# A change to a kernel

A Trainium2 kernel in raw Bass. Each change is traced through the code before it is run; then its result is given, and at the end why.

## The inputs

From the reference program:

~~~python
kernel_name = 'mk_metaformer_d2_conv_nchw1024_r4_6d2b71'
~~~

The reference program's inputs, by name, type and shape:

~~~text
x: float32 [16, 256, 16, 16]
L0_conv_conv_w: float32 [8, 8]
L0_conv_conv_b: float32 [8]
L0_conv_gn_w: float32 [8]
L0_conv_gn_b: float32 [8]
L0_ffn_gate_w: float32 [8, 256]
L0_ffn_w1: float32 [8, 512, 256]
L0_ffn_w2: float32 [8, 256, 512]
L0_ffn_w3: float32 [8, 512, 256]
L1_conv_weight: float32 [256, 256]
L1_conv_bias: float32 [256, 1]
L1_ffn_gate_w: float32 [256, 8]
L1_ffn_gate_b: float32 [8]
L1_ffn_w1: float32 [8, 256, 1024]
L1_ffn_b1: float32 [8, 1024]
L1_ffn_w2: float32 [8, 1024, 256]
L1_ffn_b2: float32 [8, 256]
~~~

## The kernel

This version passes the check below. Parts that the changes do not touch are left out, as marked.

~~~python
from contextlib import ExitStack
import concourse.bass as bass
from concourse import mybir
ALU = mybir.AluOpType
ACT = mybir.ActivationFunctionType
AX = mybir.AxisListType
F32 = mybir.dt.float32
F16 = mybir.dt.float16
I32 = mybir.dt.int32
U32 = mybir.dt.uint32
P = 128
NB, C, HW = 16, 256, 16
L = HW * HW
# ... lines 14 to 17 left out
CG = 8
NG = P // CG
E = 8
FH = (512, 1024)
TILE = 256
TILES = (2 * NB * L + E * TILE) // TILE
GROUPS = TILES * TILE // P
XSCALE = 1024.0
BIG = 2.0 ** 14
def bass_metaformer(nc, x, conv_w, conv_b, gn_w, gn_b, gate0, w1, w2, w3, weight, bias,
                    gate1, gate1_b, v1, b1, v2, b2, out):
    ctx = ExitStack()
    with ctx:
# ... lines 31 to 41 left out
        yb = bank[6]
        misc = bank[7]
        tok = sb("tok", [P, NT, C])
        region = sb("region", [P, 8192])
        wreg = sb("wreg", [P, 32768])
        line = region[:, 0:2048].rearrange("p (r k b l) -> p r k b l", r=2, k=KC, b=NB)
        sig = region[:, 2048:4096].rearrange("p (r k b l) -> p r k b l", r=2, k=KC, b=NB)
        fold = region[:, 4096:6144].rearrange("p (b n) -> p b n", b=NB)
        rows = region[:, :].bitcast(F16).rearrange("p (t c) -> p t c", t=NT)
        rows_bits = region[:, :].bitcast(U32).rearrange("p (t c) -> p t c", t=NT)
        gate_act = region[:, 0:2048].rearrange("p (h n) -> p h n", h=4)
        hid_hi = region[:, 2048:3072].bitcast(F16).rearrange("p (c n) -> p c n", n=TILE)
        hid_lo = region[:, 3072:4096].bitcast(F16).rearrange("p (c n) -> p c n", n=TILE)
        hid = region[:, 6144:7168].rearrange("p (h n) -> p h n", h=2)
        LAG = 4
        b2_all = region[:, 5648:7696].rearrange("p (e c) -> p e c", e=E)
        x_rows = region[:, 4096:5136].bitcast(F16).rearrange("p (j g c) -> p j g c", j=2, g=2)
        x_bits = region[:, 4096:5136].bitcast(U32).rearrange("p (j g c) -> p j g c", j=2, g=2)
        x_weights = region[:, 4096:5136].rearrange("p (j g c) -> p j g c", j=2, g=2)[:, :, :, C:C + 2]
        y_pair = region[:, 1024:2048].rearrange("p (j g c) -> p j g c", j=2, g=2)
        y_rows = region[:, 5136:5648].rearrange("p (g c) -> p g c", g=2)
        choice = region[:, 7696:7696 + 2 * GROUPS + 4].rearrange("p (n k) -> p n k", k=2)
        weighed = region[:, 7864:7872].rearrange("p (j g k) -> p j g k", j=2, g=2)
        weights = region[:, 7872:7880].rearrange("p (j g) -> p j g", j=4)
        factors_y = region[:, 7880:7888].rearrange("p (j g) -> p j g", j=4)
        g = wreg[:, 0:8192].rearrange("p (k n) -> p k n", k=KC)
        gated = wreg[:, 8192:24576].rearrange("p (r k n) -> p r k n", r=2, k=KC)
        x_in = wreg[:, 16384:24576].rearrange("p (b k n) -> p b k n", b=NB, k=KC)
        w1_s = wreg[:, 0:8192].bitcast(F16).rearrange("p (e k s n) -> p e k s n", e=E, k=KC, s=2)
        w3_s = wreg[:, 8192:16384].bitcast(F16).rearrange("p (e k s n) -> p e k s n", e=E, k=KC, s=2)
# ... lines 72 to 77 stand in the diff
        chunk_in = wreg[:, 24576:30720].rearrange("p (j n) -> p j n", j=SLOTS)
        v_s = wreg[:, 0:8192].bitcast(F16).rearrange("p (j q m s n) -> p j q m s n", j=2, q=4, m=2, s=2)
        mix = region[:, 5120:6144].rearrange("p (j r k n) -> p j r k n", j=2, r=2, k=KC)
        sig_mix = region[:, 6144:7168].rearrange("p (j k n) -> p j k n", j=2, k=KC)
        own = iter((region[:, a:b] for a, b in [(7168 + 64 * n, 7232 + 64 * n) for n in range(7)]))
        four = lambda v: v.rearrange("p (r k b) -> p r k b", r=2, k=KC)
        coef, a_gn, b_gn, soft, shift = (four(next(own)) for _ in range(5))
        ends = next(own)[:, 0:KC * NB].rearrange("p (k b) -> p k b", k=KC)
        soft_in = next(own)
        soft_t = region[0:64, 7616:7872].rearrange("p (a n) -> p a n", a=2)
        soft_s = region[0:64, 7872:7904].rearrange("p (a n) -> p a n", a=2)
        in_group = region[:, 7904:8032]
        conv_bd = region[:, 8032:8160]
        columns = sb("columns", [P, 4, UT * C])
        xn = columns[:, 0:2].rearrange("p j (a c) -> p j a c", a=UT)
        xt = columns[:, 2:4].rearrange("p j (k n) -> p j k n", k=KC)
        RING = 4
        ident = sb("ident", [P, P])
        ident16 = sb("ident16", [P, P], F16)
        ones16 = sb("ones16", [P, 2], F16)
        small8 = region[0:CG, 8176:8176 + CG + 3]
        repeat8 = region[0:CG, 5120:5120 + P]
        small = region[:, 8160:8160 + CG + 5]
        st_lg = sb("st_lg", [P, NT * 10])
        st = st_lg[:, 0:NT * 6].rearrange("p (t s) -> p t s", s=6)
        tmp = st_lg[:, NT * 6:].rearrange("p (q t) -> p q t", q=4)
        logits = st_lg[:, 0:NT * E].rearrange("p (t e) -> p t e", e=E)
        st_gn = xt[:, 0].rearrange("p k n -> p (k n)")[:, 0:384].rearrange("p (n s) -> p n s", s=6)
        x_cols = columns[:].rearrange("p j n -> p (j n)").bitcast(F16).rearrange(
            "p (j r s k n) -> p j r s k n", j=RING, r=2, s=2, k=KC)
        conv1_nat = wreg[:, 30720:31232].rearrange("p (q i) -> p q i", q=KC)
        gate1_raw = wreg[:, 31232:31232 + KC * E].rearrange("p (k e) -> p k e", k=KC)
        bias_cols, part_of_c = wreg[:, 31248:31250], wreg[:, 31264:31264 + P]
        row_sums, row_means = wreg[:, 31392:31394], wreg[:, 31394:31396]
        logits1 = wreg[:, 8192:8192 + NT * E].rearrange("p (t e) -> p t e", e=E)
        rstd1 = wreg[:, 8448:8448 + NT]
        gate_parts = wreg[:, 8512:8512 + NT * 2 * E].rearrange("p (t e) -> p t e", e=2 * E)
        xn1 = wreg[:, 9216:13312].rearrange("p (i j a c) -> p i j a c", i=4, j=2, a=UT)
# ... lines 116 to 139 left out
        bounds = sb("bounds", [P, E + 1], I32)
# ... lines 141 to 143 left out
        bias_rows = routed
        now = region[:, 7888:7896].bitcast(U32).rearrange("p (b g m) -> p b g m", b=2, g=2)
        first_rows = region[:, 7896:7902].bitcast(U32)
        count16 = sb("count16", [P, P], F16)
        lane = sb("lane", [P, 4])
        pair_word = wreg[:, 32704:32704 + 2 * NT]
        pair_halves = pair_word.bitcast(F16).rearrange("p (s v) -> p s v", v=2)
        b1_t = sb("b1_t", [P, E, 8])
        norms = wreg[:, 32256:32256 + 4 * E].rearrange("p (q m) -> p q m", m=2)
        own1 = iter(wreg[:, 32320 + 24 * n:32344 + 24 * n] for n in range(6))
        by_expert = lambda name: [sb(name, [P, E, 3]), next(own1).rearrange("p (e m) -> p e m", m=3)]
        peak, peak_all, pw, inv, scl = (by_expert(name) for name in ("peak", "peak_all", "pw", "inv", "scl"))
        fac = [sb("fac", [P, 3, E]), next(own1).rearrange("p (m e) -> p m e", m=3)]
# ... lines 157 to 177 left out
        def pairs(eng, body, first=0):
            body(first)
            with eng.Fori(first + 1, HB) as i:
# ... lines 181 to 193 left out
        scratch = wreg[:, 32256:32768]
        nat_loaded, nat_turned, nat_copied, bias_loaded = sem("nat_loaded"), sem("nat_turned"), sem("nat_copied"), sem("bias_loaded")
# ... lines 196 to 211 left out
        part_hi, part_lo, v_hi, v_lo, rest_hi = sem("part_hi"), sem("part_lo"), sem("v_hi"), sem("v_lo"), sem("rest_hi")
# ... lines 213 to 216 left out
        w_scale, w_turned, w_hi, w_lo = two("w_scale"), sem("w_turned"), sem("w_hi"), sem("w_lo")
# ... lines 218 to 220 left out
        z_ready, silu_done, hid_ready, hi_ready, lo_ready = two("z_ready"), two("silu_done"), sem("hid_ready"), two("hi_ready"), two("lo_ready")
        y_ready, y_copied, y_free, y_put = two("y_ready"), two("y_copied"), sem("y_free"), sem2("y_put")
# ... lines 223 to 237 left out
        def load_raw(eng, e):
            raw = raw_v[e % 3]
            for k in range(KC):
                eng.dma_start(raw[:, 2 * k:2 * k + 2, 0], v1[e, k * P:(k + 1) * P].rearrange("p (h n) -> p h n", h=2)
                              ).then_inc(raw_loaded[e % 3], 16)
            for c in range(2):
                eng.dma_start(raw[:, :, 1, c * C:(c + 1) * C], v2[e].rearrange("(q c p) d -> p q c d", c=2, p=P)[:, :, c]
                              ).then_inc(raw_loaded[e % 3], 16)
# ... lines 246 to 251 left out
        def halves_in_loop(e, edges):
            tiles = edges[e + 1] - edges[e]
# ... lines 254 to 257 left out
        @block.sync
        def _(sp):
            for q in range(4):
                sp.dma_start(x_in[:, 4 * q:4 * q + 4].rearrange("p b k n -> p (b k) n"),
                             x[4 * q:4 * q + 4].rearrange("b (k p) l -> p (b k) l", p=P)).then_inc(x_loaded[q], 16)
            sp.dma_start(conv1_nat, weight.rearrange("(q p) i -> p q i", p=P)).then_inc(nat_loaded, 16)
            sp.dma_start(gate0_nat, gate0).then_inc(nat_loaded, 16)
            sp.dma_start(b1_nat, b1.rearrange("e (c n) -> (e c) n", n=P)).then_inc(nat_loaded, 16)
            sp.dma_start(small8[:, 0:CG], conv_w.rearrange("o i -> i o"), allow_slow_non_contiguous=True).then_inc(params, 16)
            for c, v in enumerate((conv_b, gn_w, gn_b)):
                sp.dma_start(small8[:, CG + c:CG + c + 1], v.rearrange("(c a) -> c a", a=1)).then_inc(params, 16)
            sp.dma_start(gate1_raw, gate1.rearrange("(k p) e -> p k e", p=P)).then_inc(gates_loaded, 16)
            sp.dma_start(bias_cols, bias.rearrange("(k p) a -> p (k a)", p=P), allow_slow_non_contiguous=True).then_inc(gates_loaded, 16)
            def load_stage0(e, j, loaded):
                for m, w in enumerate((w1, w3)):
                    sp.dma_start(stage0[:, j, m].rearrange("p (c d) -> p c d", c=4),
                                 w[bass.ds(e, 1)].rearrange("a (c p) d -> p (a c) d", p=P)).then_inc(loaded[j], 16)
                sp.dma_start(stage0[:, j, 2].rearrange("p (c h) -> p c h", c=KC),
                             w2[bass.ds(e, 1)].rearrange("a (c p) h -> p (a c) h", p=P)).then_inc(loaded[j], 16)
            def store_rows(f, i):
                for j in range(2):
                    sp.wait_ge(rows_ready[j], HB * f + i + 1)
                at = bass.ds(i * 4 * P, 4 * P)
                sp.dma_start(rows_x[f][at, 0:C].rearrange("(t p) c -> p t c", p=P),
                             rows_bits[:, bass.ds(4 * i, 4), :]).then_inc(rows_stored[f], 16)
            def store_tokens(f, i):
                at = bass.ds(i * 4 * P, 4 * P)
                sp.dma_start(rows_y[f][at].rearrange("(t p) c -> p t c", p=P),
                             tok[:, bass.ds(4 * i, 4), :]).then_inc(rows_stored[f], 16)
            def store_spare(f):
# ... lines 288 to 293 stand in the diff
                                 ).then_inc(tok_loaded[f][i % 4], 16)
            for n in range(CHUNKS):
                free(sp, summed, n - SLOTS + 1)
                load_chunk(sp, n)
            sp.wait_ge(summed, CHUNKS)
            for e in range(2):
                load_stage0(e, e, stage_loaded)
            for e in range(E):
                store_rows(0, e)
                if e + 2 < E:
                    sp.wait_ge(w_turned, 6 * e + 6)
                    load_stage0(e + 2, e % 2, stage_loaded)
            for i in range(HB):
                store_tokens(0, i)
            store_spare(0)
            def turn_rows(f, n):
                for r in range(2):
                    free(sp, xc_ready[r][f], 16 * n)
# ... lines 312 to 317 stand in the diff
                    turn_rows(f, n)
# ... lines 319 to 335 stand in the diff
            with sp.Fori(0, HB) as i:
                store_rows(1, i)
                store_tokens(1, i)
            store_spare(1)
            total = turn_tiles(1)
            for r in range(2):
                sp.wait_ge(xc_ready[r][1], 16 * total + 32)
            sp.wait_ge(y_free, total // 2 * 64 + 48)
            load_tokens(1)
        CONSTS = 22
        @block.gpsimd
        def _(pool):
            ones, wide_i = scratch[:, 0:P], scratch[:, 2 * P:3 * P].bitcast(I32)
            nc.gpsimd.memset(ones, 1.0).then_inc(consts, 1)
            nc.gpsimd.memset(ident[:], 0.0).then_inc(consts, 1)
            nc.gpsimd.memset(scratch[:, P:2 * P], 0.0).then_inc(consts, 1)
            nc.gpsimd.memset(ones16[:], 1.0).then_inc(consts, 1)
            nc.gpsimd.iota(int_e[:, 0, :], [[-1, E]], base=E, channel_multiplier=0).then_inc(consts, 1)
            nc.gpsimd.iota(wide_i, [[1, P]], base=0, channel_multiplier=0).then_inc(consts, 1)
            nc.gpsimd.iota(int_e[:, 1, 0:1], [[0, 1]], base=0, channel_multiplier=1).then_inc(consts, 1)
            nc.gpsimd.iota(int_e[:, 1, 1:3], [[P, 2]], base=(2 * NT + 1) * P, channel_multiplier=1).then_inc(consts, 1)
            ids_i = scratch[:, 3 * P:3 * P + 2 * NT].bitcast(I32)
            nc.gpsimd.iota(ids_i, [[1, 2 * NT]], base=1, channel_multiplier=0).then_inc(consts, 1)
            nc.gpsimd.memset(lane[:, 3:4], 1.0).then_inc(consts, 1)
            pool.wait_ge(consts, 10)
            nc.gpsimd.tensor_copy(pair_halves[:, :, 0], int_e[:, 1, 0:1].to_broadcast([P, 2 * NT])).then_inc(consts, 1)
            nc.gpsimd.tensor_copy(pair_halves[:, :, 1], ids_i).then_inc(consts, 1)
            nc.gpsimd.tensor_copy(count16[:], wide_i).then_inc(consts, 1)
            nc.gpsimd.tensor_copy(lane[:, 0:3], int_e[:, 1, 0:3]).then_inc(consts, 1)
            nc.gpsimd.affine_select(out=ident[:], in_=ident[:], compare_op=ALU.not_equal, fill=1.0, base=0,
# ... lines 366 to 390 left out
                gate_by_rows(nc.gpsimd, r, k).then_inc(pool_mid, 1)
                pool.wait_ge(pool_mid, n + 1)
                gate_by_columns(nc.gpsimd, r, k).then_inc(gated_by_pool, 1)
            def fetch(f, b, r, row_list):
                nc.gpsimd.indirect_dma_start(x_bits[:, b, r, 0:C + 2], None, rows_x[f],
                                             bass.IndirectOffsetOnAxis(ap=row_list, axis=0)
                                             ).then_inc(xr_loaded[r][f], 16)
            def after(n, waits):
                with pool.Fori(n, n + 1) as m:
                    waits(m)
            def spread_peaks(f):
                nc.gpsimd.partition_all_reduce(peak_all[f][:].rearrange("p e m -> p (e m)"), peak[f][:].rearrange("p e m -> p (e m)"),
                                               P, bass.bass_isa.ReduceOp.max).then_inc(peak_spread[f], 1)
            def feed_experts(f):
                if f == 0:
                    pool.wait_ge(peak_ready, 1)
                    spread_peaks(0)
                    pool.wait_ge(nat_copied, 5)
                    pool.wait_ge(peak1_ready, 1)
                    spread_peaks(1)
                pool.wait_ge(moves_ready[f], 1)
                pool.wait_ge(rows_stored[f], 32 * HB + 16)
                pool.wait_ge(weights_kept[f], 17)
                def first_fetch(n):
                    for r in range(2):
                        free(pool, xr_loaded[r][f], 16 * n)
                        free(pool, xc_ready[r][f], 16 * (n - 1))
                        free(pool, weights_ready[f], n - 1)
                        fetch(f, n % 2, r, first_rows[:, 2 * n + r:2 * n + r + 1])
                later = 2 - 2 * f
# ... lines 421 to 432 stand in the diff
                    for g_ in range(2):
                        nc.gpsimd.indirect_dma_start(rows_y[f], bass.IndirectOffsetOnAxis(ap=now[:, b, g_, 1:2], axis=0),
                                                     (y_pair[:, b], y_rows)[f][:, g_, :], None, compute_op=ALU.add
                                                     ).then_inc((y_put[b], y_free)[f], 16)
                with pool.Fori(0, total // 2) as p:
                    for b in range(2):
                        t = 2 * p + b
                        for r in range(2):
                            pool.wait_ge(xr_loaded[r][f], 16 * t + 48)
                        if f == 0:
                            pool.wait_ge(y_put[b], 32 * p + 16)
                        copy_lists(t, b)
                        def may_fetch(m):
                            pool.wait_ge(lists_copied[f], m + 1)
                            for r in range(2):
                                pool.wait_ge(xc_ready[r][f], 16 * m + 32)
                            pool.wait_ge(weights_ready[f], m + 2)
                        after(t, may_fetch)
                        for r in range(2):
                            fetch(f, 1 - b, r, now[:, b, r, 0:1])
                        after(t, lambda m: pool.wait_ge(y_copied[f], m + 1 + later))
                        put(b)
                half = total // 2
                last = half * 2
                if f == 0:
                    after(half, lambda m: pool.wait_ge(y_put[0], 32 * m + 16))
                copy_lists(last, 0)
                def may_put(m):
                    pool.wait_ge(lists_copied[f], m + 1)
                    if f == 1:
                        pool.wait_ge(y_free, 32 * m + 16)
                after(last, may_put)
                after(total, lambda m: pool.wait_ge(y_copied[f], m + later))
                put(0)
                def all_done(m):
                    for r in range(2):
                        pool.wait_ge(xr_loaded[r][f], 16 * m + 48)
                    if f == 1:
                        pool.wait_ge(y_free, 32 * m + 48)
                after(last, all_done)
                if f == 0:
                    for b in range(2):
                        after(half, lambda m: pool.wait_ge(y_put[b], 32 * m + 48 - 32 * b))
            def add_bias(i):
                pool.wait_ge(stats, NT * 2 + 4 * i + 4 + 16 * (i // 4))
                for j in range(2):
                    pool.wait_ge(xn_turned[j], HB * 2 + i + 1)
                    t = tok[:, 4 * i + 2 * j:4 * i + 2 * j + UT, :]
                    nc.gpsimd.tensor_tensor(t, t, bias_rows[:].unsqueeze(1).to_broadcast([P, UT, C]), ALU.add
                                            ).then_inc(bias_added[j], 1)
            for f in range(2):
                feed_experts(f)
                if f == 0:
                    pool.wait_ge(bias_loaded, 16)
# ... lines 487 to 493 left out
        def _(pe):
# ... lines 495 to 587 left out
            def routing(f):
# ... lines 589 to 609 left out
                with pe.Fori(1, HB - 1) as i:
                    lists(i)
                lists(HB - 1, stop=True)
            def stage_turns(e, first, end):
                j = e % 2
                pe.wait_ge(stage_loaded[j], of_slot(j) + 48 * (e // 2 + 1))
                for q in range(first, end):
                    m, k = divmod(q, 2)
                    to = halves_bank(e, q)
                    free(pe, w_lo, 6 * e + q - 3)
# ... lines 620 to 628 left out
            def up(f, e, h, n):
                ws, b = (w1_s, w3_s) if f == 0 else (v_s,), n % RING
                for c in (2 * h, 2 * h + 1):
# ... lines 632 to 642 left out
                    if f == 0 or c % 2:
                        last.then_inc(z_ready[f], 1)
# ... lines 645 to 669 left out
            def experts(f, edges):
                halves = FH[f] // (2 * P)
                if f == 0:
                    pe.wait_ge(w_lo, 6 * E)
                pe.wait_ge(fac_ready[f], 1)
                for e in range(E):
                    if f == 1:
                        pe.wait_ge(v_lo, 4 + e)
                        if e:
                            with pe.Fori(edges[e], edges[e] + 1) as n:
                                pe.wait_ge(part_lo, n + 1)
                    with pe.Fori(edges[e], edges[e + 1]) as n:
# ... lines 682 to 685 left out
                        if f == 0:
                            of = e - 1 + (n - edges[e] + 63) // 64 if e else e
# ... lines 688 to 692 left out
                if f == 0:
                    with pe.Fori(edges[E], edges[E] + 1) as n:
                        down0(lambda c, s_: w2_s[:, E - 1, c, s_, :], n)
            edge = lambda e: pe.value_load(bounds[0:1, e:e + 1], min_val=0, max_val=TILES)
# ... lines 697 to 732 left out
        def _(act):
# ... lines 734 to 750 left out
            with act.Fori(0, HB) as i:
# ... lines 752 to 756 left out
            def squares(first, end):
                for n in range(first, min(end, CHUNKS)):
# ... lines 759 to 762 left out
            for r in range(2):
                if r == 1:
                    squares(4, 12)
                for k in range(KC):
                    act.wait_ge(gates_psum, r * KC + k + 1)
                    act.activation(sig[:, r, k].rearrange("p b l -> p (b l)"), zb[2 * r + k][:], ACT.Sigmoid,
                                   bias=small[:, CG:CG + 1], scale=(1.0 / HW if r == 0 else 1.0)).then_inc(sig_ready, 1)
# ... lines 770 to 775 left out
            for q in range(KC):
                act.activation(conv1_nat[:, q], conv1_nat[:, q], ACT.Identity, bias=row_means[:, q:q + 1]).then_inc(nat_mid, 1)
# ... lines 778 to 790 left out
            def mix_gates(i):
                for j in range(2):
                    act.wait_ge(mix_psum[j], i + 1)
                    free(act, mix_turned[j], i)
                    for k in range(KC):
                        last = act.activation(sig_mix[:, j, k], zb[j][:, k * L:(k + 1) * L], ACT.Sigmoid,
                                              bias=shift[:, 1, k, bass.ds(2 * i + j, 1)])
# ... lines 798 to 805 left out
            def result_rows(i):
                act.wait_ge(half_normed, i // 4 + 1)
                for j in range(2):
                    if i >= 4:
                        act.wait_ge(rows_ready[j], HB + i - 3)
                    for h in range(UT):
                        t = 4 * i + 2 * j + h
                        last = act.activation(xn1[:, i % 4, j, h, :], tok[:, t, :], ACT.Identity, bias=mean[:, t:t + 1], scale=rstd[:, t:t + 1])
# ... lines 814 to 819 left out
                for j in range(2):
                    to_columns(2, i, j)
            def route(f):
                if f == 0:
                    deviation(1)
                    act.wait_ge(summed, CHUNKS)
                    act.activation(norms.rearrange("p q m -> p (q m)"), norms.rearrange("p q m -> p (q m)"), ACT.Sqrt
                                   ).then_inc(norms_ready, 1)
                    act.wait_ge(w_scale[0], 1)
                def highs(e):
                    for q in range(6):
                        act.wait_ge(w_turned, 6 * e + q + 1)
                        m, k = divmod(q, 2)
                        to = (w1_s, w3_s)[m][:, e, k, 0, :] if m < 2 else w2_s[:, e, 2 * k:2 * k + 2, 0, :]
                        src = halves_bank(e, q)[:] if m < 2 else halves_bank(e, q)[:].rearrange("p (c n) -> p c n", c=2)
                        act.activation(to, src, ACT.Copy, scale=scl[0][:, e, m:m + 1]).then_inc(w_hi, 1)
                def units(i):
                    for j in range(2):
                        act.wait_ge(xn_ready[j], HB + i + 1)
                        act.activation(rows[:, bass.ds(4 * i + 2 * j, UT), 0:C], xn[:, j], ACT.Copy, scale=XSCALE
                                       ).then_inc(rows_hi[j], 1)
                        to_columns(1, i, j)
                if f == 0:
                    for i in range(HB):
                        units(i)
                        highs(i)
                else:
                    result_columns(0)
                    result_columns(1)
                    deviation(2, 0)
# ... lines 850 to 857 stand in the diff
                    deviation(2, 1)
                    for i in range(2):
                        result_columns(6 + i)
                        result_rows(2 + i)
                    deviation(3, 1)
                act.wait_ge(exp_in, 2 * f + 1)
                act.activation(ex, (logits, logits1)[f], ACT.Exp).then_inc(exp_out, 1)
                act.wait_ge(exp_in, 2 * f + 2)
                act.activation(tok_w.rearrange("p t k -> p k t"), top[:, 0:2, :], ACT.Exp).then_inc(exp_out, 1)
                for i in range(4, HB if f == 1 else 4):
                    result_rows(i)
                act.wait_ge(weights_kept[f], 1)
                act.dma_start(rows_x[f].rearrange("(t p) c -> p t c", p=P)[:, :, C:C + 2], tok_w.bitcast(U32)
                              ).then_inc(weights_kept[f], 16)
                def lanes(i):
                    for n, b in enumerate(BY_ACT):
                        if f or not isinstance(i, int):
                            act.wait_ge(lanes_listed, 3 * HB * f + 3 * i + n - 2)
                        act.activation(far_sq[:, n], count16[:], ACT.Square, scale=-1.0,
                                       bias=lane_f[:, b % 2, bass.ds(4 * i + b // 2, 1)]).then_inc(far_known, 1)
                    for n, b in enumerate(BY_ACT):
                        if f or not isinstance(i, int):
                            act.wait_ge(list_taken, 8 * HB * f + 8 * i + b - 7)
                        act.wait_ge(far_known, 3 * HB * f + 3 * i + n + 1)
                        act.activation(hot_lane[:, b], far_sq[:, n], ACT.Relu, scale=-1.0, bias=lane[:, 3:4]).then_inc(lanes_listed, 1)
                act.wait_ge(slots_known, f + 1)
                pairs(act, lanes)
            def part_highs(e, q):
                for m in range(2):
                    last = act.activation(split_part(e, m, 0, q), part(raw_v[e % 3][:, :, m], q), ACT.Copy, scale=scl[1][:, e, m:m + 1])
                return last
            def first_highs(total):
                with act.Fori(total, total + 1) as m:
                    act.wait_ge(z_ready[0], 4 * m)
                act.wait_ge(raw_loaded[0], 64)
                for q in range(4):
                    part_highs(0, q).then_inc(v_hi, 1)
            def loop_highs(e, n, first):
                act.wait_ge(raw_loaded[e % 3], 64 * (e // 3 + 1))
# ... lines 897 to 906 stand in the diff
                act.wait_ge(y_put[0], 32 * (before // 2) + 16)
                act.wait_ge(y_put[1], 32 * (before * 63 // 64 // 2) + 16)
                for g_ in range(2):
                    last = act.activation(y_pair[:, bass.ds((n + 1) % 2, 1), g_, :].rearrange("p a c -> p (a c)"), yb[:, g_ * C:(g_ + 1) * C], ACT.Copy,
                                          scale=factors_y[:, bass.ds((n + 3) % 4, 1), g_:g_ + 1].rearrange("p a b -> p (a b)"))
                last.then_inc(y_copied[0], 1)
# ... lines 913 to 924 stand in the diff
                                for c in (2 * h, 2 * h + 1):
                                    act.wait_ge(z_ready[0], 2 * halves * n + c + 1)
                                    act.activation(gate_act[:, h, (c % 2) * TILE:(c % 2 + 1) * TILE], zb[c][:, 0:TILE], ACT.Silu,
                                                   scale=fac[f][:, 0, e:e + 1]).then_inc(silu_done[f], 1)
                            else:
                                act.wait_ge(z_ready[1], halves * n + h + 1)
                                for c in range(2):
                                    last = act.activation(gate_act[:, h, c * TILE:(c + 1) * TILE], zb[h][:, c * TILE:(c + 1) * TILE],
                                                          ACT.Silu, bias=b1_t[:, e, 2 * h + c:2 * h + c + 1], scale=fac[f][:, 0, e:e + 1])
                                last.then_inc(silu_done[f], 1)
                        if f == 0:
                            result_of_last(n)
                            for c in range(4):
                                act.wait_ge(hid_ready, LAG * n + LAG + c + 1)
                                act.activation(hid_hi[:, c], hid[:, c // 2, (c % 2) * TILE:(c % 2 + 1) * TILE], ACT.Copy
                                               ).then_inc(hi_ready[f], 1)
                        else:
                            if e + 1 < E:
                                loop_highs(e + 1, n, edges[e])
                            act.wait_ge(y_half, n + 1)
                            act.wait_ge(weights_ready[f], n + 1)
                            for g_ in range(2):
# ... lines 947 to 954 stand in the diff
            act.wait_ge(w_scale[1], 1)
            act.wait_ge(w_lo, 6 * E)
            experts(0, edges)
            with act.Fori(edges[E], edges[E] + 1) as m:
                act.wait_ge(factors_y_ready, m)
                result_of_last(m)
            first_highs(edges[E])
            route(1)
            experts(1, [edge(e) for e in range(E + 1)])
            for u in range(NB):
                to = (xt, xn)[u % 4 // 2][:, u % 2].rearrange("p a b -> p (a b)")
                act.wait_ge(fin_turned, u + 1)
                free(act, fin_stored[u % 4], u // 4 * 16)
                act.activation(to, turn[u % 2][:], ACT.Copy).then_inc(fin_copied, 1)
                act.wait_ge(fin_copied, u + 1)
                act.dma_start(out[u:u + 1].rearrange("a (k p) l -> p (a k) l", p=P), to.rearrange("p (k n) -> p k n", k=KC)
                              ).then_inc(fin_stored[u % 4], 16)
            for n in range(4):
                act.wait_ge(fin_stored[n], 16 * NB // 4)
        @block.vector
        def _(dve):
            done = [0]
            def chain(ins):
                done[0] += 1
                ins.then_inc(step, 1)
                dve.wait_ge(step, done[0])
            def deviations(s, count, eps, half=0):
                at = slice(half * (NT // 2), (half + 1) * (NT // 2)) if s in (2, 3) else slice(0, NT)
                a, b = (st[:, at] if s < 4 else st_gn), [tmp[:, q, at] if s < 4 else tmp_gn[:, q, :] for q in range(4)]
                m, v, r = (mean[:, at], var[:, at], (rstd1 if s == 2 else rstd[:])[:, at]) if s < 4 else (mean_gn, var_gn, rstd_gn)
# ... lines 985 to 1013 left out
            with dve.Fori(0, HB) as i:
# ... lines 1015 to 1125 left out
            with dve.Fori(0, HB - 1) as i:
# ... lines 1127 to 1155 left out
            def route(f):
# ... lines 1157 to 1199 left out
                if f == 1:
                    for loaded in y_put:
                        dve.wait_ge(loaded, 16)
# ... lines 1203 to 1247 left out
                chain(dve.memset(bounds[:, 0:1], 0))
                chain(dve.tensor_copy(bounds[:, 1:E + 1], per_e[:, 0, :]))
# ... lines 1250 to 1314 left out
            def first_lows():
                for q in range(4):
                    dve.wait_ge(v_hi, q + 1)
                    part_lows(0, q).then_inc(v_lo, 1)
            def loop_lows(e, n, first):
                dve.wait_ge(part_hi, n + 1)
                part_lows(e, (n - first) % 4).then_inc(part_lo, 1)
            def rest_of(e, edges):
                dve.wait_ge(raw_loaded[e % 3], 64 * (e // 3 + 1))
                if e > 1:
                    with dve.Fori(edges[e - 1], edges[e - 1] + 1) as n:
# ... lines 1326 to 1329 left out
                first = halves_in_loop(e - 1, edges)
                with dve.Fori(first, 8) as j:
# ... lines 1332 to 1335 left out
                with dve.Fori(first, 8) as j:
                    hi, lo = hi_lo(j)
                    dve.scalar_tensor_tensor(lo, part(raw, j), scale(j), hi, ALU.mult, ALU.subtract)
                dve.memset(marks[:, 1:2], 0.0).then_inc(v_lo, 1)
            def lows0(e):
                for q in range(6):
                    m, k = divmod(q, 2)
                    dve.wait_ge(w_hi, 6 * e + q + 1)
                    if m < 2:
                        to, hi = ((w1_s, w3_s)[m][:, e, k, s_, :] for s_ in (1, 0))
                        src = halves_bank(e, q)[:]
                    else:
                        to, hi = (w2_s[:, e, 2 * k:2 * k + 2, s_, :] for s_ in (1, 0))
                        src = halves_bank(e, q)[:].rearrange("p (c n) -> p c n", c=2)
                    dve.scalar_tensor_tensor(to, src, scl[0][:, e, m:m + 1], hi, ALU.mult, ALU.subtract).then_inc(w_lo, 1)
            def factors(f):
                p = [pw[f][:, :, m] for m in range(3)]
                if f == 0:
                    chain(dve.tensor_scalar(fac[f][:, 0], p[0], 2.0 ** -24, None, ALU.mult))
                    chain(dve.tensor_scalar(fac[f][:, 1], inv[f][:, :, 0], 2.0 ** -19, None, ALU.mult))
                    chain(dve.scalar_tensor_tensor(per_e[:, 0], p[0], 2.0 ** -19, p[1], ALU.mult, ALU.mult))
                    last = dve.tensor_tensor(fac[f][:, 2], per_e[:, 0], p[2], ALU.mult)
                else:
                    chain(dve.tensor_scalar(fac[f][:, 0], p[0], 2.0 ** -24, None, ALU.mult))
                    chain(dve.scalar_tensor_tensor(per_e[:, 0], p[2], 2.0 ** -8, p[0], ALU.mult, ALU.max))
                    chain(dve.reciprocal(per_e[:, 1], per_e[:, 0]))
                    chain(dve.tensor_scalar(fac[f][:, 1], per_e[:, 1], 2.0 ** 5, None, ALU.mult))
                    last = dve.scalar_tensor_tensor(fac[f][:, 2], per_e[:, 0], 2.0 ** -19, p[1], ALU.mult, ALU.mult)
                last.then_inc(fac_ready[f], 1)
                dve.wait_ge(fac_ready[f], 1)
            def pick_weights(f, n):
                for r in range(2):
                    dve.wait_ge(xr_loaded[r][f], 16 * n + 16)
                one = lambda v, sides: v[:, bass.ds(n if isinstance(n, int) else n % sides, 1)]
                dve.tensor_tensor(one(weighed, 2), one(x_weights, 2), choice[:, bass.ds(2 * n, 2), :].rearrange("p (j g) k -> p j g k", j=1),
                                  ALU.mult).then_inc(weighed_ready[f], 1)
                dve.wait_ge(weighed_ready[f], n + 1)
# ... lines 1373 to 1380 stand in the diff
                pick_weights(f, 0)
                for e in range(E):
                    if f == 1 and e + 1 < E:
                        rest_of(e + 1, edges)
                    with dve.Fori(edges[e], edges[e + 1]) as n:
                        pick_weights(f, n + 1)
                        if f == 0:
                            dve.wait_ge(weights_ready[f], n + 1)
                            dve.tensor_scalar(factors_y[:, bass.ds(n % 4, 1), :], weights[:, bass.ds(n % 4, 1), :],
                                              fac[f][:, 2, e:e + 1], None, ALU.mult).then_inc(factors_y_ready, 1)
                        for h in range(halves):
                            if f == 1:
                                dve.wait_ge(silu_done[f], halves * n + h + 1)
                            to_hi, to_lo = (v[:, 2 * h:2 * h + 2].rearrange("p c n -> p (c n)") for v in (hid_hi, hid_lo))
                            if f == 0:
                                half = lambda v, c: v[:, (c % 2) * TILE:(c % 2 + 1) * TILE]
                                for c in (2 * h, 2 * h + 1):
                                    dve.wait_ge(silu_done[f], LAG * n + c + 1)
                                    dve.wait_ge(lo_ready[f], LAG * n + c + 1)
                                    dve.scalar_tensor_tensor(half(hid[:, h], c), zb[c][:, TILE:2 * TILE], fac[f][:, 1, e:e + 1],
                                                             half(gate_act[:, h], c), ALU.mult, ALU.mult).then_inc(hid_ready, 1)
                            else:
                                dve.tensor_scalar(to_hi, gate_act[:, h], fac[f][:, 1, e:e + 1], None, ALU.mult
                                                  ).then_inc(hi_ready[f], 1)
                                dve.wait_ge(hi_ready[f], halves * n + h + 1)
                                dve.scalar_tensor_tensor(to_lo, gate_act[:, h], fac[f][:, 1, e:e + 1], to_hi, ALU.mult, ALU.subtract
                                                         ).then_inc(lo_ready[f], 1)
                        if f == 0:
                            for c in range(4):
                                dve.wait_ge(hi_ready[f], LAG * n + LAG + c + 1)
                                dve.tensor_tensor(hid_lo[:, c], half(hid[:, c // 2], c), hid_hi[:, c], ALU.subtract
                                                  ).then_inc(lo_ready[f], 1)
                        if f == 1:
                            if e + 1 < E:
                                loop_lows(e + 1, n, edges[e])
                            dve.wait_ge(y_ready[f], n + 1)
                            dve.wait_ge(y_free, 32 * n + 16)
                            dve.scalar_tensor_tensor(y_rows, yb[:].rearrange("p (g c) -> p g c", g=2), fac[f][:, 2, e:e + 1],
                                                     b2_all[:, e].unsqueeze(1).to_broadcast([P, 2, C]), ALU.mult, ALU.add
                                                     ).then_inc(y_half, 1)
            scales(0)
            factors(0)
            route(0)
            scales(1)
            factors(1)
# ... lines 1426 to 1431 stand in the diff
            experts(1, [edge(e) for e in range(E + 1)])
_INS = ["x", "L0_conv_conv_w", "L0_conv_conv_b", "L0_conv_gn_w", "L0_conv_gn_b", "L0_ffn_gate_w", "L0_ffn_w1",
        "L0_ffn_w2", "L0_ffn_w3", "L1_conv_weight", "L1_conv_bias", "L1_ffn_gate_w", "L1_ffn_gate_b", "L1_ffn_w1",
        "L1_ffn_b1", "L1_ffn_w2", "L1_ffn_b2"]
def kernel(**inputs):
    import numpy as _np
    import concourse.bacc as _bacc
    from concourse import mybir as _mybir
    from concourse.bass_utils import run_bass_kernel_spmd as _run
    nc = _bacc.Bacc("TRN2", target_bir_lowering=False, num_devices=1)
    shape = inputs["x"].shape
    arrays, args = {}, []
    for name in _INS:
        a = _np.ascontiguousarray(inputs[name])
        if name == "x":
            a = a.reshape(NB, C, L)
        arrays[f"in_{name}_dram"] = a
        args.append(nc.dram_tensor(f"in_{name}_dram", a.shape, _mybir.dt.from_np(a.dtype), kind="ExternalInput").ap())
    args.append(nc.dram_tensor("out_dram", (NB, C, L), _mybir.dt.float32, kind="ExternalOutput").ap())
    bass_metaformer(nc, *args)
    r = _run(nc, [arrays], core_ids=[0])
    return r.results[0]["out_dram"].reshape(shape)
~~~

## The check

Each version is built for the chip and then run in the instruction-level simulator with its race detector on. The run must end, and the outputs must be finite and agree with the reference within bounds. A version can fail by a data race, a semaphore race, a deadlock, NaN or inf, wrong values, a read of memory that it has not written, or a refusal by the build. The simulator fills memory that was never written with NaN and refuses most reads of bytes that still belong to an earlier tile.

## Change 1, to the kernel above

~~~diff
--- before.py
+++ after.py
@@ -72,6 +72,7 @@
         w2_s = wreg[:, 16384:24576].bitcast(F16).rearrange("p (e c s n) -> p e c s n", e=E, c=4, s=2)
         stage0 = wreg[:, 24576:30720].rearrange("p (j m n) -> p j m n", j=2, m=3)
         marks = region[:, 7861:7863]
+        spare_column = region[:, 7863:7864]
         raw_at = (24576, 16384, 20480)
         raw_v = [wreg[:, at:at + 4096].rearrange("p (q m n) -> p q m n", q=4, m=2) for at in raw_at]
         CHUNKS0, CHUNKS, SLOTS = 3 * E, 7 * E, 6
@@ -288,6 +289,8 @@
                 sp.dma_start(rows_y[f][NT * P:].rearrange("(t p) c -> p t c", p=P), tok[:, 0:2, :]).then_inc(rows_stored[f], 16)
             def load_tokens(f):
                 for i in range(HB):
+                    if f == 0 and i == 4:
+                        sp.dma_start(bias_rows[:], bias.rearrange("c a -> (c a)").partition_broadcast(P)).then_inc(bias_loaded, 16)
                     if i >= 4:
                         sp.wait_ge(tok_loaded[f][i % 4], 16 + 16 * f)
                     sp.dma_start(tok[:, 4 * i:4 * i + 4, :], rows_y[f][i * 4 * P:(i + 1) * 4 * P].rearrange("(t p) c -> p t c", p=P)
@@ -312,6 +315,10 @@
                     sp.wait_ge(xr_loaded[r][f], 16 * (n + 1))
                     to = x_cols[:, bass.ds(n % RING, 1), r].rearrange("p j s k n -> p (j s k) n")
                     sp.dma_start_transpose(to, x_rows[:, bass.ds(n % 2, 1), r, 0:2 * C].rearrange("p j c -> p (j c)")).then_inc(xc_ready[r][f], 16)
+            def turn_behind(f, first, end):
+                with sp.Fori(first, end) as n:
+                    sp.wait_ge(z_ready[f], 4 * n + 4)
+                    turn_rows(f, n + RING)
             def turn_tiles(f):
                 sp.wait_ge(moves_ready[f], 1)
                 for n in range(2):
@@ -319,17 +326,29 @@
                 total = sp.value_load(bounds[0:1, E:E + 1], min_val=E, max_val=TILES)
                 for n in range(2, RING):
                     turn_rows(f, n)
-                with sp.Fori(0, total + 2 - RING) as n:
-                    sp.wait_ge(z_ready[f], 4 * n + 4)
-                    turn_rows(f, n + RING)
+                if f == 0:
+                    sp.wait_ge(w_lo, 6 * E)
+                    load_raw(sp, 0)
+                    turn_behind(0, 0, total + 2 - RING)
+                else:
+                    sp.wait_ge(v_lo, 4)
+                    load_raw(sp, 3)
+                    edges = [sp.value_load(bounds[0:1, e:e + 1], min_val=0, max_val=TILES) for e in range(5)]
+                    for e in range(4):
+                        turn_behind(1, edges[e], edges[e + 1])
+                        with sp.Fori(edges[e + 1], edges[e + 1] + 1) as n:
+                            sp.wait_ge(part_lo, n + 1)
+                        load_raw(sp, e + 4)
+                    turn_behind(1, edges[4], total + 2 - RING)
                 return total
             total = turn_tiles(0)
             even = total // 2 * 2
             for waited, each, more in ((y_put[0], 16, 48), (y_put[1], 16, 16), (xr_loaded[0][0], 16, 48), (xr_loaded[1][0], 16, 48)):
                 with sp.Fori(even, even + 1) as m:
                     sp.wait_ge(waited, each * m + more)
-            sp.dma_start(bias_rows[:], bias.rearrange("c a -> (c a)").partition_broadcast(P)).then_inc(bias_loaded, 16)
             load_tokens(0)
+            for e in (1, 2):
+                load_raw(sp, e)
             for waited, each, more in ((xc_ready[0][0], 16, 32), (xc_ready[1][0], 16, 32)):
                 with sp.Fori(total, total + 1) as m:
                     sp.wait_ge(waited, each * m + more)
@@ -421,12 +440,12 @@
                 first_fetch(0)
                 total = pool.value_load(bounds[0:1, E:E + 1], min_val=E, max_val=TILES)
                 first_fetch(1)
+                first_fetch(2)
                 if f == 0:
                     for b in range(2):
                         pool.dma_start(gate_b[:, b * 4:b * 4 + 4], gate1_b[b * 4:b * 4 + 4].partition_broadcast(P)).then_inc(y_put[b], 16)
                 else:
                     pool.dma_start(b2_all, b2.partition_broadcast(P)).then_inc(y_free, 16)
-                first_fetch(2)
                 def copy_lists(t, b):
                     nc.gpsimd.tensor_copy(now[:, b], moves[:, bass.ds(2 * t, 2), :]).then_inc(lists_copied[f], 1)
                 def put(b):
@@ -850,8 +869,6 @@
                     for i in range(2, 5):
                         result_columns(i)
                     deviation(3, 0)
-                    for e in (1, 2, 3):
-                        load_raw(act, e)
                     result_columns(5)
                     for i in range(2):
                         result_rows(i)
@@ -897,10 +914,6 @@
                 act.wait_ge(v_lo, 4 + e)
                 act.wait_ge(part_lo, n + 1)
                 part_highs(e, (n - first) % 4).then_inc(part_hi, 1)
-            def next_raw(e, first):
-                with act.Fori(first, first + 1) as n:
-                    act.wait_ge(part_lo, n + 1)
-                load_raw(act, e)
             def result_of_last(n):
                 act.wait_ge(y_ready[0], n + 1)
                 before = n * 63 // 64
@@ -913,12 +926,11 @@
             def experts(f, edges):
                 halves = FH[f] // (2 * P)
                 act.wait_ge(fac_ready[f], 1)
+                act.activation(spare_column, fac[f][:, 0, 0:1], ACT.Silu)
                 if f == 0:
                     act.sem_inc(hi_ready[0], LAG)
                     act.sem_inc(y_copied[0], 1)
                 for e in range(E):
-                    if f == 1 and 0 < e and e + 3 < E:
-                        next_raw(e + 3, edges[e])
                     with act.Fori(edges[e], edges[e + 1]) as n:
                         for h in range(halves):
                             if f == 0:
@@ -947,8 +959,6 @@
                                 last = act.activation(y_rows[:, g_, :], y_rows[:, g_, :], ACT.Copy,
                                                       scale=weights[:, bass.ds(n % 4, 1), g_:g_ + 1].rearrange("p a b -> p (a b)"))
                             last.then_inc(y_copied[f], 1)
-                    if f == 0 and e == 0:
-                        load_raw(act, 0)
             route(0)
             edge = lambda e: act.value_load(bounds[0:1, e:e + 1], min_val=0, max_val=TILES)
             edges = [edge(e) for e in range(E + 1)]
@@ -1373,8 +1383,6 @@
                 dve.tensor_reduce(one(weights, 4), one(weighed, 2), AX.X, ALU.add).then_inc(weights_ready[f], 1)
             def experts(f, edges):
                 halves = FH[f] // (2 * P)
-                for loaded in (y_put, [y_free])[f]:
-                    dve.wait_ge(loaded, 16)
                 if f == 0:
                     dve.sem_inc(hid_ready, LAG)
                     dve.sem_inc(lo_ready[0], LAG)
@@ -1426,6 +1434,8 @@
             edge = lambda e: dve.value_load(bounds[0:1, e:e + 1], min_val=0, max_val=TILES)
             edges = [edge(e) for e in range(E + 1)]
             experts(0, edges)
+            for b in range(2):
+                dve.wait_ge(y_put[b], 16)
             first_lows()
             dve.sem_inc(part_lo, 1)
             route(1)
~~~

### Trace

1. The hunks in order.
- a. New view `spare_column = region[:, 7863:7864]`, one fp32 column between `marks` (7861:7863) and `weighed` (from 7864).
- b. `load_tokens`: the `bias_rows` DMA (`bias_loaded`) moves in, at `f == 0 and i == 4`.
- c. New `turn_behind`, the old loop with bounds as arguments (`z_ready`, `xc_ready`).
- d. `turn_tiles`: SP issues `load_raw` 0 after `w_lo >= 48`, 3 after `v_lo >= 4`, 4 to 7 after `part_lo`; 1 and 2 after `load_tokens(0)`. Touches `raw_v`, `raw_loaded`.
- e. Pool: `first_fetch(2)` moves ahead of the `gate_b` and `b2_all` DMAs.
- f. ACT loses `load_raw` 1, 2, 3 in `route`, and `next_raw`.
- g. ACT `experts`: new Silu into `spare_column`; the `next_raw` call and `load_raw(act, 0)` go.
- h. DVE `experts` loses its opening waits; `y_put >= 16` moves behind `experts(0, edges)`.

2. The slots. `raw_at = (24576, 16384, 20480)`, 4096 words each. Slot 0 (experts 0, 3, 6) lies on `stage0` and `chunk_in`; slot 1 (1, 4, 7) and slot 2 (2, 5) lie on `w2_s` (16384:24576). Each `load_raw` is KC = 256/128 = 2 plus 2 DMAs, 64 counts, matching `64 * (e // 3 + 1)`.

3. Load 0. Is `stage0` free at `w_lo >= 6 * E`? `lows0` raises `w_lo` once per q after `w_hi`, which follows `w_turned`, raised by PE as it turns the stage. At 48 all 48 turns have finished reading. `chunk_in` is closed by the earlier `sp.wait_ge(summed, CHUNKS)`. The readers wait `raw_loaded[0] >= 64` in `first_highs`.

4. Loads 1 and 2 overwrite `w2_s`. The last reader is `down0(... w2_s[:, E - 1 ...], n)` at n = total. SP first waits `y_put[0] >= 16 * even + 48`. With total = 40: 688. The count is 16 (`gate_b`) + 32 × 20 in the loop = 656, plus the final `put(0)` = 688. That put follows `y_copied[0] >= total + 2`. `y_copied[0]` is 1 by `sem_inc`, plus one per `result_of_last(n)` for n = 0..40, so 42 needs n = 40, which waits `y_ready[0] >= 41`. The increment of `y_ready` is left out; its count of total + 1 matches the last `down0`. The write is ordered behind it.

5. Load 3 overwrites slot 0 after `v_lo >= 4`. `first_lows` raises `v_lo` four times, each after `v_hi`, so ACT's and DVE's reads of expert 0's raw data have ended, and `raw_loaded[0]` has been waited at 64 by ACT. `v_lo` passes 4 later through `rest_of`, but those increments come from DVE after the first four. No other increment can meet 4 early.

6. Loads 4 to 7. After `turn_behind(1, edges[e], edges[e + 1])` SP waits `part_lo >= edges[e + 1] + 1` and loads e + 4. The old ACT code at expert e' waited `part_lo >= edges[e'] + 1` and loaded e' + 3 for e' = 1..4; with e' = e + 1 the value and the slot agree. `part_lo` is 1 by `sem_inc` plus one per tile. For edges = 0, 5, 10, ...: value 6 means `loop_lows(1, n)` ran for n = 0..4. `rest_of(1)` precedes those on DVE, and each `loop_lows` waits `part_hi`. So the readers of slot 1 have ended before load 4. With an empty expert the value is met earlier, exactly as in the old wait; total ≥ 32 tiles (2 × 4096 / 256) over 8 experts.

7. Can SP's new wait close a cycle? At the wait for `part_lo >= 6`, SP has turned tiles up to 4 + RING = 8. Tile 4 needs only its own columns, so `part_lo` reaches 6. Pool stalls at most on `xc_ready >= 16 * m + 32` for t = 8, after put(7), and tile 4 needs `y_free` only through put(3). Expert 4's data is first needed in `rest_of(4)` at the start of expert 3. The final range `edges[4]` to `total - 2` is non-empty if experts 4 to 7 hold more than two tiles. `value_load` of `bounds` follows `moves_ready[f]`, as the `total` load does. The register budget for five more values: the Trainium skill does not say.

8. The bias DMA. It is now issued after four token DMAs, still behind the waits on `y_put` and `xr_loaded`. Its reader waits `pool.wait_ge(bias_loaded, 16)`. Own semaphore, single use, closed.

9. The new Silu. It reads `fac[f][:, 0, 0:1]` after `act.wait_ge(fac_ready[f], 1)`; fp32 SBUF in and out is legal for ScalarE. The input is a finite small factor. It writes word 7863 of `region`. Who else uses it? `choice` ends at 7696 + 2 × 80 + 4 = 7860 (TILES = (8192 + 2048)/256 = 40, GROUPS = 80). `soft_t` covers 7616:7872, a first-phase view. `rows` and `rows_bits` cover all of `region`: NT = 32 rows of 256 words... 8192/32 = 256 words a row, so `rows_bits[:, t, :]` is the whole row and word 7863 lies in row 30 (7680:7936), column 183.

10. Who reads row 30? `store_rows(f, 7)` DMAs `rows_bits[:, 28:32, :]` and raises `rows_stored[f]`. For f = 0 it is issued on SP at e = 7 after `rows_ready[j] >= 8`. Its completion is waited only by `pool.wait_ge(rows_stored[f], 32 * HB + 16)` in the printed lines.

11. Does ACT reach the Silu ordered behind that completion? Before `experts(0)` ACT runs `route(0)`, waiting on `exp_in`, `weights_kept`, `slots_known`, `list_taken`, `far_known`, then `w_scale[1]`, `w_lo`, `fac_ready[0]`. `fac_ready[0]` comes from `factors(0)`, before DVE's `route(0)`. `w_scale[1]` depends on Pool's `spread_peaks(1)`, which stands before Pool's `rows_stored` wait. `w_lo >= 48` depends on `load_stage0(7)`, issued at e = 5, before `store_rows(0, 7)`. None of these carries the DMA's completion. The old first ACT write into `region` in `experts` came after `z_ready`, which follows `xc_ready`, `xr_loaded` and Pool's fetch behind `rows_stored`. The new Silu stands ahead of that chain. Parts of DVE's `route` are left out; whether they wait on `rows_stored` is not shown. By the printed lines the write to word 7863 is unordered against the DMA read of rows 28 to 31, for f = 0 and again for f = 1.

12. Pool reorder and DVE waits. `gate_b` is read in `route(1)`, which waits `y_put >= 16`. `b2_all` is read after `y_free >= 32 * n + 16`. With the DMA now behind `first_fetch(2)`, which waits `weights_ready >= 1`, the old opening DVE wait would have deadlocked against `pick_weights(f, 0)`; its removal resolves that. DVE's writes to `weighed` follow `xr_loaded`, hence `rows_stored`. The new `y_put[b] >= 16` after `experts(0)` comes late, when the count has passed 16; Pool waits `32 * p + 16` before each put, so 16 is met first by the `gate_b` DMA alone.

13. Weighing. The moved loads, the bias DMA and the Pool reorder close on printed waits. The Silu into `spare_column` writes a word that `store_rows(0, 7)` reads, with no printed wait between them; that pair exists on every schedule and is met at the start of ACT's `experts(0)`. A semaphore complaint over the late `y_put` wait would come later and is less likely. The forecast is a data race on `region` word 7863.

Verdict before the run: it fails with a data race (chance of passing: 25 in 100).

### Result

The version failed with a data race.

~~~text
RaceCondition: Single-core race (core 0)
WRITE(region) without proper synchronization with prior op READ(region) that updates rows_stored1 to 240, but this WRITE only waited on rows_stored1 >= 0. The prior op is SDMA packets on HWDGE queue of SP (qSPDynamicHW) engines 0,1,2,3,4,5,6,7,8,9,10,11,12,13,14,15 (#219 on engine 0).
Prior Instruction I-462 :  SP DMACopy out=[dt.uint32@rows_x1_set:R[SP_tmp_454][[258, 128], [33024, 4], [1, 256]], R64[SP_bcreg1_lo:SP_bcreg1_hi]] in=[dt.uint32@region_set:R[SP_tmp_460][[8192, 128], [256, 4], [1, 256]], R64[SP_bcreg1_lo:SP_bcreg1_hi]] queue=qSPDynamicHW mode=Copy oob_is_err=True cce_op=AluOpType.bypass single_packet=False ant_dge_precooked=True  update:S[rows_stored1]+=16
Current Instruction I-7623 : ACT Activation wait:S[fac_ready1]>=1 out=[dt.float32@region_set+7863:[[8192, 128], [1, 1]]] in=[dt.float32@wreg_set+32440:[[32768, 128], [1, 1]], 0, 1, 0] func=ActivationFunctionType.Silu 
~~~

## Trying a fix

Step 11 found this fault. ACT's I-7623 writes `region` word 7863 after only `fac_ready1 >= 1`; SP's I-462 is `store_rows(1, 7)`, whose completion makes `rows_stored1` 240, step 10's row-30 read. The spare-column Silu needs Pool's full-total wait, `32 * HB + 16`.

~~~diff
--- before.py
+++ after.py
@@ -927,4 +927,5 @@
                 halves = FH[f] // (2 * P)
                 act.wait_ge(fac_ready[f], 1)
+                act.wait_ge(rows_stored[f], 32 * HB + 16)
                 act.activation(spare_column, fac[f][:, 0, 0:1], ACT.Silu)
                 if f == 0:
~~~

Sixteen row and token stores give 256 and the spare store 16, so 272 counts every store in both phases and leaves no later increment. SP issues each phase's stores without needing ACT's `experts` of the same phase, so no cycle appears. The column stays where it was and no space is added. What remains is a second fault behind this one, in the phase-1 `part_lo` waits and raw loads on SP; the recount in steps 5 to 7 makes that unlikely. Chance of passing: 86 in 100.

The patched version passed the check.

The run bears out the added wait; the patched version was not run on a chip. The patch cures the fault: 272 is the full count of `rows_stored[f]`, so the read of row 30 has ended. It gives up overlap of the early Silu with the last stores for f = 1. The cause's "needs" is too strong: a column outside `region` would also do. No run tested the moved loads alone.

## Why change 1 failed

A write by a compute instruction must be ordered behind the completion of every earlier DMA that reads its bytes. The Trainium skill, DMA: Bandwidth & Descriptors, says that only the full completion count shows that all of a DMA's data has landed. Before the change, ACT's first write into `region` in `experts` followed `z_ready`, and so, likely through PE's left-out wait, `xc_ready`, `xr_loaded` and Pool's wait on the stores. On a chip (not run) a late DMA would store the Silu value over two fp16 entries of row 30 in every partition.

The trace in hindsight. Steps 9 to 11 decided it. Step 13 is false in placing the fault "at the start of ACT's `experts(0)`": the report is for `experts(1)`, and the f = 0 pair raised none; the lines that order it are likely among those left out. Step 11 traced `w_scale[1]` only to Pool, but DVE calls `scales(1)` after `route(0)`. If DVE raises `w_scale[1]` there, as is likely, ACT's wait on it also carries whatever `route(0)` waited for; before `experts(1)` ACT has, from its own `route(1)` on, only the waits of that `route(1)` and `fac_ready[1]`, from `factors(1)`, which stands ahead of DVE's `route(1)`. So for f = 0 the run does not bear out step 11's "None of these carries the DMA's completion". Step 11 rested on DVE's left-out `route`, and step 4 on the unprinted `y_ready` increment. The patched version adds one wait on ACT and keeps the rest of the change, so with that wait the moved loads, the register doubt of step 7 and the late `y_put` wait of steps 12 and 13 show no fault in the simulator.

To carry over. When a change adds a throwaway write into a supposedly spare word of a shared buffer, check every view that covers the word, those that span the whole buffer included, and check in each pass that the writing engine's waits lead back to the end of every earlier use of those bytes, which for a DMA is its full completion count.
